# A change to a kernel

A Trainium2 kernel in raw Bass. Each change is traced through the code before it is run; then its result is given, and at the end why.

## The inputs

The reference program's inputs, by name, type and shape:

~~~text
L0_attn_feat_patch: float32 [2, 2048, 256]
L0_attn_ln_w: float32 [256]
L0_attn_ln_b: float32 [256]
L0_attn_in_proj_W: float32 [96, 256]
L0_attn_conv_w: float32 [96, 1, 3]
L0_attn_conv_b: float32 [96]
L0_attn_x_proj_W: float32 [38, 96]
L0_attn_dt_proj_W: float32 [96, 6]
L0_attn_dt_proj_b: float32 [96]
L0_attn_A_log: float32 [96, 16]
L0_attn_D_param: float32 [96]
L0_attn_out_proj_W: float32 [256, 96]
L0_ffn_router_w: float32 [8, 256]
L0_ffn_gate_up_proj: float32 [8, 256, 1024]
L0_ffn_down_proj: float32 [8, 512, 256]
L0_ffn_shared_gate_w: float32 [256, 512]
L0_ffn_shared_up_w: float32 [256, 512]
L0_ffn_shared_down_w: float32 [512, 256]
L0_c: float32 [2, 256]
L0_wmod: float32 [256, 1536]
~~~

## The kernel

This version passes the check below. Parts that the changes do not touch are left out, as marked.

~~~python
import concourse.bass as bass
from concourse import mybir
from contextlib import ExitStack
F32 = mybir.dt.float32
BF16 = mybir.dt.bfloat16
I32 = mybir.dt.int32
ALU = mybir.AluOpType
ACT = mybir.ActivationFunctionType
AX = mybir.AxisListType
P = 128
B, L, D = 2, 2048, 256
DI, NS, RK = 96, 16, 6
E, FF = 8, 512
KD, KF = D // P, FF // P
CH = 512
NC = L // CH
TPC = CH // P
U = B * TPC
NT = B * L // P
# ... lines 20 to 23 left out
RT = NT + E - 1
SR = 3 * B * NS
EW = KD * 2 * FF + KF * D
# ... lines 27 to 29 left out
LAST_SLOTS = FIRST + 3 * (U - 1) + RES + 1
PROJ = {1 + 3 * k: k for k in range(U // 2)}
STATS = 12
CONV, SILU, SPLIT, ABS, LOG_IN, LOG, STEP, STEP_U = 0, 1, 4, 16, 17, 18, 19, 20
ITEM = {2 + 3 * k: k for k in range(5)}
ITEMS = 5
SPLIT_OPS = 7
# ... lines 37 to 43 stand in the diff
        self.eng, self.sem, self.off, self.n = eng, sem, 0, 0
        self.met = None
    def inc(self, ins):
        ins.then_inc(self.sem, 1)
        self.n += 1
        return self.n
    def wait(self, n=None):
        self.eng.wait_ge(self.sem, self.off + (self.n if n is None else n))
        if self.met is not None:
            self.eng.sem_inc(self.met, 1)
    def link(self, ins):
        self.inc(ins)
        self.wait()
# ... lines 57 to 61 left out
def flat(ap):
    return ap.rearrange("p a n -> p (a n)")
def adaln_block(nc, x, lnw, lnb, inW, convw, convb, xW, dtW, dtb, alog, dpar, outW, rW, guW, dnW,
                sgW, suW, sdW, cond, wmod, consts, selc, out):
    ctx = ExitStack()
    with ctx:
        def sb(name, shape, dt=F32):
# ... lines 69 to 76 stand in the diff
        WRh = WR[:, 0:E * EW // 2].bitcast(BF16)
        WRl = WR[:, E * EW // 2:E * EW].bitcast(BF16)
# ... lines 79 to 89 stand in the diff
        aT = sb("aT", [P, 2, 2, KF, P], BF16)
        tmp = sb("tmp", [P, 2, D])
        yb = sb("yb", [P, 2, D])
        h2s = sb("h2s", [P, 2, D])
        st = sb("st", [P, U, 6])
        mv = sb("mv", [P, 2, U, 2])
        rs = sb("rs", [P, 2, U])
        nm = sb("nm", [P, 2, U])
        LG = sb("LG", [P, NT, E])
# ... lines 99 to 107 stand in the diff
            n = 1
            for s in shape:
                n *= s
            ap = WR[:, at[0]:at[0] + n]
            at[0] += n
            if len(shape) == 1:
                return ap
            names = "abcd"[:len(shape)]
            return ap.rearrange(f"p ({' '.join(names)}) -> p {' '.join(names)}",
                                **{k: v for k, v in zip(names, shape)})
        XIN = carve(2, L + 2)
        MODA = carve(B, 3, D)
# ... lines 120 to 141 left out
        spl = carve(2, CH)
# ... lines 143 to 151 left out
        assert at[0] <= E * EW
        at[0] = base_dyn
        z = carve(U, D)
        zT = carve(B, KD, CH)
        cT, scT = carve(KD, B), carve(KD, B)
        cB = carve(KD, B, P)
        assert at[0] <= E * EW
        HF = H[:, TPC:NT // B, :].rearrange("p t d -> p (t d)")
        inR = HF[:, 0:3 * D].rearrange("p (k d) -> p k d", k=3)
        xR = HF[:, 768:768 + 6 * P].rearrange("p (m x d) -> p m x d", m=3, x=2)
        dtR = HF[:, 1536:1536 + 2 * B * RK].rearrange("p (x r) -> p x r", x=2)
        outR = HF[:, 1600:1600 + 3 * KD * P].rearrange("p (k m d) -> p k m d", k=KD, m=3)
# ... lines 164 to 175 stand in the diff
        block = ctx.enter_context(nc.Block())
        def tok(c, u):
            if u < 0:
                c, u = c - 1, u + U
            return (u // TPC) * (NT // B) + c * TPC + u % TPC
        def batch(u):
            return u % U // TPC
        def Rt(c, u):
            return flat(R[:, bass.ds(tok(c, u), 1), :])
        def Ht(c, u):
            return flat(H[:, bass.ds(tok(c, u), 1), :])
# ... lines 187 to 190 left out
        def ww(c, X):
            return flat(H[:, bass.ds(NT // B + c * TPC + X * TPC // 2, TPC // 2), :])
        SLOT = [R[:, b * NT // B:b * NT // B + 2 * TPC, :].rearrange("p t d -> p (t d)") for b in range(B)]
        spill = [nc.dram_tensor(f"spill{b}", [P, 2 * TPC * D], F32, kind="Internal").ap() for b in range(B)]
        LATE = (E - 2) * EW // 2
        STAGES = ((SLOT[0], SLOT[1]),
                  (WR[:, LATE:LATE + KD * 2 * FF], WR[:, LATE + KD * 2 * FF:LATE + EW]),
                  (WR[:, E * EW // 2 + LATE:E * EW // 2 + LATE + KD * 2 * FF],
                   WR[:, E * EW // 2 + LATE + KD * 2 * FF:E * EW]))
        STAGE = [e % 3 for e in range(E - 2)] + [0, 0]
        def raw(e):
# ... lines 202 to 207 stand in the diff
            return W[:, KD * 2 * FF + k * D:KD * 2 * FF + (k + 1) * D]
        SMALL = [0]
        def walk(slot, c, n, slots=NTILE):
            for j in range(slots):
                slot(c, n, j)
        def lead(pro_slot, part):
            for j in range(*((0, 8), (8, 14), (14, PRO_SLOTS))[part]):
# ... lines 215 to 220 stand in the diff
                return None
            return u
        def reused(c, i):
            return not isinstance(c, int) or c >= 1 or i >= 2
        def scanned(c):
            return not isinstance(c, int) or c < NC
        def expert_at(c, j):
            e, r = divmod(j - EXPERTS_FROM, EXPERTS_EVERY)
# ... lines 229 to 238 left out
        def _(sp):
            def small(dst, src):
                sp.dma_start(dst, src).then_inc(S["sm"], 16)
                SMALL[0] += 16
            xv = x.rearrange("b (j p) d -> p b j d", p=P)
            for b in range(B):
                sp.dma_start(R[:, b * NT // B:(b + 1) * NT // B, :], xv[:, b]).then_inc(S["x"], 16)
            sp.dma_start(CST[:, :], consts).then_inc(S["cst"], 16)
            sp.dma_start(SELF[0:SR, :], selc).then_inc(S["cst"], 16)
            sp.dma_start(WM, wmod.rearrange("(k p) n -> p k n", p=P)).then_inc(S["wm"], 16)
            for k in range(KD):
                for b in range(B):
                    sp.dma_start(cT[:, k, b:b + 1], cond[b, k * P:(k + 1) * P].rearrange("(p a) -> p a", a=1)) \
                        .then_inc(S["wm"], 16)
            sp.wait_ge(S["z0"], 1)
# ... lines 254 to 280 left out
            def rows(x_, p0, p1, d0):
# ... lines 282 to 286 left out
                    small(par[p0:p1, x_, 5:6], dpar[d0:d0 + n].rearrange("(p a) -> p a", a=1))
            rows(0, 0, DI, 0)
            rows(0, DI, P, 0)
            rows(1, 0, D1B, D1A)
            rows(1, D1B, P, D1A)
            small(Apar[0:DI, 0:NA], alog)
# ... lines 293 to 300 stand in the diff
                sp.dma_start(wgu(STG, k, 1), suW[k * P:(k + 1) * P, :]).then_inc(S["ws"], 16)
            sp.dma_start(STG[:, KD * 2 * FF:EW].rearrange("p (k n) -> p k n", k=KF),
                         sdW.rearrange("(k p) n -> p k n", p=P)).then_inc(S["ws"], 16)
            sp.wait_ge(S["r3"], 2 * U)
            for b in range(B):
                sp.dma_start(spill[b], SLOT[b]).then_inc(S["spl"], 16)
            sp.wait_ge(S["spl"], 16 * B)
            sp.wait_ge(S["x1"], NT)
            sp.wait_ge(S["st"], NC * NTILE)
            for e in range(E):
                before = [d for d in range(e) if STAGE[d] == STAGE[e]]
                if before:
                    sp.wait_ge(S["wlg"], before[-1] + 1)
                sp.dma_start(raw(e)[0][:, 0:KD * 2 * FF].rearrange("p (k n) -> p k n", k=KD),
                             guW[e].rearrange("(k p) n -> p k n", p=P)).then_inc(landed(e, 0)[0], 16)
                if before:
                    sp.wait_ge(S["wld"], before[-1] + 1)
                sp.dma_start(raw(e)[1][:, 0:KF * D].rearrange("p (k n) -> p k n", k=KF),
                             dnW[e].rearrange("(k p) n -> p k n", p=P)).then_inc(landed(e, 1)[0], 16)
            sp.wait_ge(S["wlg"], E)
# ... lines 321 to 343 stand in the diff
            gp.wait_ge(S["gates"], 1)
            ch.met = S["holdp"]
            b0 = ch.n
            with gp.Fori(0, NC // 2) as c:
                ch.loop(b0, c, 2 * U)
                for u in range(U):
                    gp.wait_ge(S["h1"], c * U + u + 1)
                    gp.sem_inc(S["holdp"], 1)
                    ch.link(nc.gpsimd.tensor_tensor(tmp[:, u % 2, :], Ht(c, u),
                                                    MODA[:, u // TPC, GA, :], ALU.mult))
                    ch.link(nc.gpsimd.tensor_tensor(Rt(c, u), Rt(c, u), tmp[:, u % 2, :], ALU.add))
            ch.end(b0, 2 * U, NC // 2)
            gp.sem_inc(S["r0"], 1)
            def pro_slot(c, n, j):
# ... lines 358 to 361 left out
                if k >= 5 and c is not None:
                    gp.wait_ge(S["st"], c * NTILE + j + 1)
                    gp.sem_inc(S["holdp"], 1)
                src, dst = bc[0:SR, a, :], flat(BsCs[0:SR, bass.ds(n, 1), a, :])
                if k == 0:
                    gp.wait_ge(S["pv"], n * ITEMS + 1 + a)
                    gp.sem_inc(S["holdp"], 1)
# ... lines 369 to 379 left out
                else:
                    T_.tensor_copy(flat(BsCs[2 * q:3 * q, bass.ds(n, 1), a, :]), spl[2 * q:3 * q, 1, :]) \
                        .then_inc(S["bs"], 1)
                    gp.wait_ge(S["bs"], n * 2 + a + 1)
                    gp.sem_inc(S["holdp"], 1)
            def scan_tile(c, i):
                gp.wait_ge(S["sc"], c * NTILE + i + 1)
                gp.wait_ge(S["cs"], c * NTILE + i + 1)
                if reused(c, i):
                    gp.wait_ge(S["y"], c * NTILE + i - 1)
# ... lines 390 to 392 left out
            def ffn_input(f, u):
                q = f * U
                gp.wait_ge(S["n3"], q + u + 1)
                gp.sem_inc(S["holdp"], 1)
                ch.link(nc.gpsimd.tensor_tensor(Ht(f, u), Ht(f, u), MODB[:, batch(u), CB - 3, :], ALU.mult))
                if there(f, u - 2):
                    gp.wait_ge(S["ht"], q + u - 1)
                    gp.sem_inc(S["holdp"], 1)
                nc.gpsimd.tensor_tensor(h2s[:, u % 2, :], Ht(f, u), MODB[:, batch(u), SB - 3, :], ALU.add) \
                    .then_inc(S["h2"], 1)
                gp.wait_ge(S["h2"], q + u + 1)
                gp.sem_inc(S["holdp"], 1)
                nc.gpsimd.tensor_tensor(Ht(f, u), Ht(f, u), MODB[:, batch(u), SB - 3, :], ALU.add) \
                    .then_inc(S["h3"], 1)
            def slot(c, n, j):
# ... lines 408 to 413 left out
                if (e := expert_at(c, j)) is not None:
                    gp.wait_ge(S["wh"], 2 * e + 1)
                    if e >= E - 2:
                        gp.wait_ge(S["wld"], E - 2)
                    lo, hi = e * EW, e * EW + KD * 2 * FF
                    nc.gpsimd.tensor_tensor(WRl[:, lo:hi], raw(e)[0][:, 0:KD * 2 * FF], WRh[:, lo:hi], ALU.subtract) \
                        .then_inc(S["wlg"], 1)
            for part in range(3):
                lead(pro_slot, part)
            walk(slot, 0, 1)
            walk(slot, 1, 2)
            b0, per = ch.n, U + 2 * (SPLIT_OPS - 1)
            with gp.Fori(2, NC - 1) as c:
                ch.loop(b0, c - 2, per)
                walk(slot, c, c + 1)
# ... lines 429 to 448 stand in the diff
            nc.scalar.activation(scT[:, :, :], cT[:, :, :], ACT.Silu).then_inc(S["a0"], 1)
            def root(c, which, rvs, sqs):
                act.wait_ge(S[rvs], c + 1)
                nc.scalar.activation(rs[:, which, :], rs[:, which, :], ACT.Sqrt).then_inc(S[sqs], 1)
            def normed(c, nms):
                act.wait_ge(S[nms], c + 1)
                act.sem_inc(S["holda"], 1)
            def normalise_x(c):
                act.wait_ge(S["nm1"], c * 2 + 2)
                act.sem_inc(S["holda"], 1)
# ... lines 459 to 467 left out
            def front(c):
# ... lines 469 to 476 left out
                act.sem_inc(S["holda"], 1)
# ... lines 478 to 483 left out
            act.wait_ge(S["sm"], SMALL[0])
            nc.scalar.activation(Apar[:, :], Apar[:, :], ACT.Exp).then_inc(S["a0"], 1)
            act.wait_ge(S["m0"], 1)
            act.wait_ge(S["t0"], 1)
# ... lines 488 to 492 left out
            def pro_slot(c, n, j):
                if j == SILU:
                    for X in range(2):
                        act.wait_ge(S["cv"], n * 2 + X + 1)
                        act.sem_inc(S["holda"], 1)
                        nc.scalar.activation(uu(n, X), cv[:, X, :], ACT.Silu, bias=par[:, X, 3:4]).then_inc(S["u"], 1)
                if (k := ITEM.get(j - 1)) is not None:
                    act.wait_ge(S["pi"], n * ITEMS + k + 1)
                    if k < 2:
                        nc.scalar.activation(bc[0:SR, k, :], PS[0:SR, item_bank(c), :], ACT.Copy).then_inc(S["pv"], 1)
                    elif k == 2:
                        nc.scalar.activation(dr[0:B * RK, :], PS[0:B * RK, item_bank(c), :], ACT.Copy).then_inc(S["pv"], 1)
                    else:
                        nc.scalar.activation(vz[:, k - 3, :], PS[:, item_bank(c), :], ACT.Identity, bias=par[:, k - 3, 4:5]) \
                            .then_inc(S["pv"], 1)
                if j == ABS:
                    act.wait_ge(S["pv"], n * ITEMS + ITEMS)
                    for X in range(2):
                        nc.scalar.activation(et[:, X, :], vz[:, X, :], ACT.Abs).then_inc(S["ab"], 1)
                    for X in range(2):
                        act.wait_ge(S["ab"], n * 2 + X + 1)
                        nc.scalar.activation(et[:, X, :], et[:, X, :], ACT.Exp, scale=-1.0).then_inc(S["ex"], 1)
                if j == LOG:
                    for X in range(2):
                        act.wait_ge(S["wl"], n * 2 + X + 1)
                        nc.scalar.activation(cv[:, X, :], cv[:, X, :], ACT.Ln).then_inc(S["sp"], 1)
            def scan_tile(c, i):
# ... lines 520 to 524 left out
                act.sem_inc(S["holda"], 1)
# ... lines 526 to 534 left out
            def ffn_slot(f, j):
                q = f * U
                if (u := tile_at(f, j, HID_HI)) is not None:
                    act.wait_ge(S["atp"], q + u + 1)
                    nc.scalar.activation(flat(aT[:, u % 2, 0, :, :]), PS[:, 6, :], ACT.Copy).then_inc(S["atv"], 1)
                if (u := tile_at(f, j, IN_HI)) is not None:
                    act.wait_ge(S["ht"], q + u + 1)
                    nc.scalar.activation(flat(hT[:, u % 2, 0, :, :]), PS[:, 6, 0:D], ACT.Copy).then_inc(S["htv"], 1)
                if (u := tile_at(f, j, TANH)) is not None:
                    act.wait_ge(S["gg"], q + u + 1)
# ... lines 545 to 555 left out
            def split_expert(e):
                if e >= E - 2:
                    act.wait_ge(S["wlg"], E - 2)
                    act.wait_ge(S["wld"], E - 2)
# ... lines 560 to 562 left out
            def slot(c, n, j):
# ... lines 564 to 573 left out
            act.wait_ge(S["ws"], 16 * (2 * KD + 1))
# ... lines 575 to 577 left out
            act.wait_ge(S["wsl"], 2)
# ... lines 579 to 584 left out
            act.wait_ge(S["s1"], 1)
# ... lines 586 to 588 left out
            for t in range(NT):
                nc.scalar.activation(H[:, t, :], H[:, t, :], ACT.Copy, scale=S1[:, t:t + 1]).then_inc(S["xr"], 1)
            def step5(s, par_):
                if not isinstance(s, int) or s < RT:
                    act.wait_ge(S["ht5"], s + 1)
                    nc.scalar.activation(flat(hT[:, par_, 0, :, :]), PS[:, 2, 0:D], ACT.Copy).then_inc(S["htv5"], 1)
                if not isinstance(s, int) or 1 <= s <= RT:
                    act.wait_ge(S["gu5"], s)
                    nc.scalar.activation(sg[:, 1 - par_, :], PS[:, 4 * (1 - par_), :], ACT.Tanh, scale=0.5) \
                        .then_inc(S["sg5"], 1)
                if not isinstance(s, int) or 2 <= s <= RT + 1:
                    act.wait_ge(S["at5"], s - 1)
                    nc.scalar.activation(flat(aT[:, par_, 0, :, :]), PS[:, 6, :], ACT.Copy).then_inc(S["atv5"], 1)
            for s in range(3):
                step5(s, s % 2)
            with act.Fori(0, (RT - 3) // 2) as k:
                for s in range(2):
# ... lines 606 to 616 stand in the diff
            ch = Chain(v, S["dch"])
            ch.link(V.memset(HF[:, 0:ROWS_END], 0.0))
            ch.link(V.memset(XIN[:, :, :], 0.0))
# ... lines 620 to 626 stand in the diff
                ch.inc(V.bn_stats(stx[:, t, :], R[:, tok(t // U, t % U), :]))
            v.wait_ge(S["a0"], 1)
            V.tensor_copy(cB[:, :, :, :], scT[:, :, :].unsqueeze(3).to_broadcast([P, KD, B, P])).then_inc(S["b0"], 1)
            for t in range(NT):
                ch.wait(n0 + t + 1)
                ch.inc(V.bn_aggr(mvx[:, t, :], stx[:, t, :]))
            ch.wait()
            ch.link(V.tensor_scalar(rsx[:, :], mvx[:, :, 1], EPS, None, ALU.add))
            V.reciprocal(rsx[:, :], rsx[:, :]).then_inc(S["rv1"], 1)
            v.wait_ge(S["cst"], 32)
# ... lines 637 to 653 left out
            def norm_in(c):
                V.tensor_copy(rs[:, 0, :], rsx[:, bass.ds(c * U, U)]).then_inc(S["nm1"], 1)
                V.tensor_copy(nm[:, 0, :], nmx[:, bass.ds(c * U, U)]).then_inc(S["nm1"], 1)
            def modulate(c):
# ... lines 658 to 661 left out
                for u in range(U):
                    ch.wait(n0 + u + 1)
                    V.tensor_tensor(Ht(c, u), Ht(c, u), MODA[:, u // TPC, SA, :], ALU.add).then_inc(S["h1"], 1)
            def stats_h(c):
# ... lines 666 to 668 left out
                if ch.met is not None:
                    v.sem_inc(S["holdv"], 1)
# ... lines 671 to 692 left out
            v.sem_inc(S["mev"], 1)
            modulate(0)
            norm_in(1)
            v.wait_ge(S["t0"], 1)
# ... lines 697 to 712 left out
            v.sem_inc(S["e0"], 1)
# ... lines 714 to 719 left out
            v.sem_inc(S["m1"], 1)
# ... lines 721 to 730 left out
            v.sem_inc(S["gates"], 1)
            stats_h(0)
            ch.met = S["holdv"]
            b0, per = ch.n, 2 * U + 1 + U
# ... lines 735 to 741 left out
            def pro_slot(c, n, j):
                if j in (CONV, CONV + 1):
# ... lines 744 to 747 left out
                    V.scalar_tensor_tensor(cv[:, X, :], XIN[:, X, bass.ds(n * CH + 2, CH)], par[:, X, 2:3],
                                           cv[:, X, :], ALU.mult, ALU.add).then_inc(S["cv"], 1)
                if j == ABS:
                    v.wait_ge(S["pv"], n * ITEMS + ITEMS)
                    for X in range(2):
                        V.tensor_scalar(dl(n, X), vz[:, X, :], 0.0, None, ALU.max).then_inc(S["mx"], 1)
                if j == LOG_IN:
                    for X in range(2):
                        v.wait_ge(S["ex"], n * 2 + X + 1)
                        ch.link(V.tensor_scalar(cv[:, X, :], et[:, X, :], 1.0, None, ALU.add))
                        V.scalar_tensor_tensor(et[:, X, :], cv[:, X, :], -1.0, et[:, X, :], ALU.add, ALU.subtract) \
                            .then_inc(S["wl"], 1)
# ... lines 760 to 775 left out
            def scan_tile(c, i):
# ... lines 777 to 783 left out
                V.tensor_tensor_scan(hs[:, i % 2, :], dA[:, i % 2, :], PS[:, i % 2, :], state[:, i:i + 1],
                                     ALU.mult, ALU.add).then_inc(S["sc"], 1)
                if i == NA:
                    y_out(c, 0)
            def proj_slot(c, f, j):
                if j == 0:
                    y_out(f, 1)
                if (k := proj_in(c, j)) is not None:
                    bank = proj_bank(c, k)
                    v.wait_ge(S["o"], f * U + 2 * k + 2)
                    for u in (2 * k, 2 * k + 1):
                        ch.link(V.tensor_tensor(yb[:, u % 2, :], PS[:, bank, (u % 2) * D:(u % 2 + 1) * D],
                                                MODA[:, u // TPC, GA, :], ALU.mult))
                        V.tensor_tensor(Rt(f, u), Rt(f, u), yb[:, u % 2, :], ALU.add).then_inc(S["x1"], 1)
                if j == STATS:
# ... lines 799 to 802 left out
                    v.sem_inc(S["holdv"], 1)
# ... lines 804 to 807 left out
            def ffn_slot(f, j):
                q = f * U
                if (u := tile_at(f, j, HID_HI)) is not None:
                    v.wait_ge(S["atv"], q + u + 1)
                    V.tensor_tensor(flat(aT[:, u % 2, 1, :, :]), PS[:, 6, :], flat(aT[:, u % 2, 0, :, :]),
                                    ALU.subtract).then_inc(S["atl"], 1)
                if (u := tile_at(f, j, IN_HI)) is not None:
                    v.wait_ge(S["htv"], q + u + 1)
                    V.tensor_tensor(flat(hT[:, u % 2, 1, :, :]), PS[:, 6, 0:D], flat(hT[:, u % 2, 0, :, :]),
                                    ALU.subtract).then_inc(S["htl"], 1)
                if (u := tile_at(f, j, HID)) is not None:
                    v.wait_ge(S["rt"], q + u + 1)
                    V.tensor_copy(flat(LG[:, bass.ds(tok(f, u), 1), :]), PS[:, 7, 0:E]).then_inc(S["lgc"], 1)
# ... lines 821 to 824 left out
                    V.tensor_tensor(av[:, p, :], av[:, p, :], PS[:, 4, :], ALU.mult).then_inc(S["a"], 1)
                if (u := tile_at(f, j, RES)) is not None:
                    v.wait_ge(S["y3"], q + u + 1)
                    ch.link(V.tensor_tensor(tmp[:, u % 2, :], PS[:, 7, D:2 * D], MODB[:, batch(u), GB - 3, :], ALU.mult))
                    V.tensor_tensor(Rt(f, u), Rt(f, u), tmp[:, u % 2, :], ALU.add).then_inc(S["r3"], 1)
            def low_parts(lo, hi, src, n, half):
                V.scalar_tensor_tensor(lo, src, 0.5 if half else 1.0, hi, ALU.mult, ALU.subtract).then_inc(S[n], 1)
            def split_expert(e):
                v.wait_ge(S["wh"], 2 * e + 2)
                if e >= E - 2:
                    v.wait_ge(S["wlg"], E - 2)
                lo, hi = e * EW + KD * 2 * FF, (e + 1) * EW
                low_parts(WRl[:, lo:hi], WRh[:, lo:hi], raw(e)[1][:, 0:KF * D], "wld", True)
            def slot(c, n, j):
# ... lines 839 to 842 left out
                if isinstance(c, int) and c == 0 and j < U * (NC - NC // 2):
                    late, u = NC // 2 + j // U, j % U
                    ch.link(V.tensor_tensor(yb[:, j % 2, :], Ht(late, u), MODA[:, u // TPC, GA, :], ALU.mult))
                    V.tensor_tensor(Rt(late, u), Rt(late, u), yb[:, j % 2, :], ALU.add).then_inc(S["r0l"], 1)
# ... lines 847 to 857 left out
            v.wait_ge(S["wsh"], 2)
# ... lines 859 to 862 left out
            v.wait_ge(S["wsl"], 2)
            walk(slot, 0, 1)
            walk(slot, 1, 2)
            b0 = ch.n
# ... lines 867 to 876 left out
            oh = flat(sg[:, :, :])[:, 0:NT * E].rearrange("p (t e) -> p t e", e=E)
            eq = flat(sg[:, :, :])[:, NT * E:2 * NT * E].rearrange("p (t e) -> p t e", e=E)
            rk = flat(av[:, :, :])[:, 0:NT * E].rearrange("p (t e) -> p t e", e=E)
            cum = flat(av[:, :, :])[:, NT * E:2 * NT * E].rearrange("p (e t) -> p e t", e=E)
            scr = h2s[:, :, :].rearrange("p a d -> p (a d)")
# ... lines 882 to 884 left out
            v.sem_inc(S["s1"], 1)
            mx = yb[:, 0, 0:NT]
# ... lines 887 to 894 left out
            v.sem_inc(S["oh"], 1)
            v.wait_ge(S["rk"], 1)
# ... lines 897 to 904 left out
            nti = yb[:, 0, 64:64 + E]
            ends = yb[:, 0, 80:80 + E]
            offs = yb[:, 0, 96:96 + E]
            ch.link(V.tensor_tensor(cmp_, inc_[:, :, NT - 1:NT].to_broadcast([P, E, NT]), jrow, ALU.is_gt))
            ch.link(V.tensor_reduce(nti, cmp_, axis=AX.X, op=ALU.add))
            ch.link(V.tensor_tensor_scan(ends, one[:, 0:E], nti, 0.0, ALU.mult, ALU.add))
            ch.link(V.tensor_tensor(offs, ends, nti, ALU.subtract))
            ch.link(V.tensor_scalar(offs, offs, float(P), None, ALU.mult))
            ch.link(V.tensor_tensor(inc_, inc_, cum, ALU.subtract))
            ch.link(V.tensor_tensor(inc_, inc_, offs.unsqueeze(2).to_broadcast([P, E, NT]), ALU.add))
            ch.link(V.tensor_tensor(rk, rk, inc_.rearrange("p e t -> p t e"), ALU.add))
# ... lines 916 to 921 stand in the diff
            for e in range(1, E - 1):
                ch.link(V.tensor_scalar(et_, jtile, ends[:, e:e + 1], None, ALU.is_ge))
# ... lines 924 to 929 stand in the diff
                    V.tensor_tensor(flat(hT[:, par_, 1, :, :]), PS[:, 2, 0:D], flat(hT[:, par_, 0, :, :]),
                                    ALU.subtract).then_inc(S["htl5"], 1)
                if not isinstance(s, int) or 1 <= s <= RT:
                    p = 1 - par_
                    v.wait_ge(S["sg5"], s)
                    ch.link(V.scalar_tensor_tensor(av[:, p, :], sg[:, p, :], 1.0, PS[:, 4 * p + 1, :], ALU.add, ALU.mult))
                    V.tensor_tensor(av[:, p, :], av[:, p, :], PS[:, 4 * p, :], ALU.mult).then_inc(S["a5"], 1)
                if not isinstance(s, int) or 2 <= s <= RT + 1:
                    v.wait_ge(S["atv5"], s - 1)
                    V.tensor_tensor(flat(aT[:, par_, 1, :, :]), PS[:, 6, :], flat(aT[:, par_, 0, :, :]),
                                    ALU.subtract).then_inc(S["atl5"], 1)
                if not isinstance(s, int) or s >= 3:
                    q = 1 - par_
                    v.wait_ge(S["y5"], s - 2)
                    if not isinstance(s, int) or s >= 5:
                        v.wait_ge(S[f"ysd{q}"], (s - 3) // 2 * 16 if isinstance(s, int) else ysw[0])
                    V.tensor_copy(yb[:, q, :], PS[:, 3, 0:D]).then_inc(S["yb5"], 1)
            ysw = [None]
            for s in range(5):
                step5(s, s % 2)
            b0 = ch.n
            with v.Fori(0, (RT - 5) // 2) as k:
                ch.loop(b0, k, 2)
                for s in range(2):
                    ysw[0] = k * 16 + 16
                    step5(k * 2 + (5 + s), (5 + s) % 2)
# ... lines 956 to 967 stand in the diff
            pe.wait_ge(S["cst"], 32)
            pe.wait_ge(S["b0"], 1)
            for b in range(B):
                for j in range(3):
                    for k in range(KD):
                        last = T.matmul(PS[:, 3 * b + j, :], cB[:, k, b, :], WM[:, k, j * CH:(j + 1) * CH],
                                        start=(k == 0), stop=(k == KD - 1))
            last.then_inc(S["m0"], 1)
            pe.wait_ge(S["mev"], 1)
            pe.wait_ge(S["sm"], SMALL[0])
            pe.wait_ge(S["z0"], 1)
# ... lines 979 to 992 left out
            for k in range(KD):
                last = T.transpose(PS[:, 5, (2 + k) * P:(2 + k) * P + E], rR[0:E, k * P:(k + 1) * P], ident[0:E, 0:E])
            last.then_inc(S["t0"], 1)
            pe.wait_ge(S["e0"], 1)
            for X, ms in ((0, (0, 1)), (1, (2,))):
                j, n = 0, len(ms) * KD
                for m in ms:
                    for k in range(KD):
                        last = T.matmul(PS[:, 7, X:X + 1], winT[:, m, k, :], lnbc[:, k:k + 1],
                                        start=(j == 0), stop=(j == n - 1))
                        j += 1
            last.then_inc(S["w0"], 1)
            pe.wait_ge(S["m1"], 1)
            def front(c):
                for u in range(U):
                    b, i = u // TPC, u % TPC
                    pe.wait_ge(S["z1"], c * U + u + 1)
                    for k in range(KD):
                        last = T.transpose(PS[:, KD * b + k, i * P:(i + 1) * P], z[:, u, k * P:(k + 1) * P], ident)
                    last.then_inc(S["zt"], 1)
                pe.wait_ge(S["zev"], c * B + B)
                for X, ops in ((0, ((0, 0), (1, 1))), (1, ((2, 1),))):
                    j, n = 0, len(ops) * KD
                    for m, b in ops:
                        for k in range(KD):
                            last = T.matmul(PS[:, 4 + X, :], winT[:, m, k, :], zT[:, b, k, :],
                                            start=(j == 0), stop=(j == n - 1))
                            j += 1
                last.then_inc(S["xin"], 1)
            with pe.Fori(0, NC - 1) as c:
                front(c)
            def pro_slot(c, n, j):
                if (k := ITEM.get(j)) is None:
                    return
                if not isinstance(n, int) or n * ITEMS + k >= 1:
                    pe.wait_ge(S["pv"], n * ITEMS + k)
# ... lines 1029 to 1033 left out
                if k < 3:
# ... lines 1035 to 1037 left out
                    for X in range(2):
                        last = T.matmul(PS[0:r, item_bank(c), :], w[:, X, :], uu(n, X), start=(X == 0), stop=(X == 1))
                else:
                    last = T.matmul(PS[:, item_bank(c), :], wdtT[0:B * RK, k - 3, :], dr[0:B * RK, :], start=True, stop=True)
                last.then_inc(S["pi"], 1)
# ... lines 1043 to 1073 left out
            def proj_pair(c, f, k):
# ... lines 1075 to 1077 left out
                for u in (2 * k, 2 * k + 1):
                    b, i = u // TPC, u % TPC
                    o = PS[:, bank, (u % 2) * D:(u % 2 + 1) * D]
                    if b == 0:
                        last = T.matmul(o, ysb[:, 0, i * P:(i + 1) * P], woutT[:, 0, :], start=True, stop=True)
                    else:
                        T.matmul(o, ysb[:, 0, i * P:(i + 1) * P], woutT[:, 1, :], start=True, stop=False)
                        last = T.matmul(o, ysb[:, 1, i * P:(i + 1) * P], woutT[:, 2, :], start=False, stop=True)
                    last.then_inc(S["o"], 1)
            def proj_slot(c, f, n, j):
                if (k := PROJ.get(j)) is not None:
                    if k == 0:
                        if n is not None:
                            pe.wait_ge(S["pv"], n * ITEMS)
                    elif n is not None:
                        pe.wait_ge(S["pv"], n * ITEMS + k)
# ... lines 1094 to 1098 left out
            def transposes(bank, src, sname):
                for k in range(KD):
                    last = T.transpose(PS[:, bank, k * P:(k + 1) * P], src[:, k * P:(k + 1) * P], ident)
                last.then_inc(S[sname], 1)
            def product(o, n, lhs, wh, wl):
                for k in range(n):
                    T.matmul(o, lhs[:, 0, k, :], wh(k), start=(k == 0), stop=False)
                    T.matmul(o, lhs[:, 0, k, :], wl(k), start=False, stop=False)
                    last = T.matmul(o, lhs[:, 1, k, :], wh(k), start=False, stop=(k == n - 1))
                return last
            def a_transposes(p, sname):
                for k in range(KF):
                    last = T.transpose(PS[:, 6, k * P:(k + 1) * P], av[:, p, k * P:(k + 1) * P], ident)
                last.then_inc(S[sname], 1)
            def router(p):
                for m in range(KD * 4):
                    last = T.matmul(PS[:, 7, 0:E], hT[:, p, m // 2 % 2, m // 4, :], wrp[:, m % 2, m // 4, :],
                                    start=(m == 0), stop=(m == KD * 4 - 1))
                last.then_inc(S["rt"], 1)
            def ffn_slot(c, f, n, j):
                q = f * U
                if (u := tile_at(f, j, IN_T)) is not None:
                    pe.wait_ge(S["h2"], q + u + 1)
                    if there(f, u - 2):
                        pe.wait_ge(S["atl"], q + u - 1)
                    elif there(f, u - 1):
                        pe.wait_ge(S["htl"], q + u)
                    transposes(6, h2s[:, u % 2, :], "ht")
                if (u := tile_at(f, j, UP)) is not None:
                    if n is not None and j - 1 in ITEM:
                        pe.wait_ge(S["pv"], n * ITEMS + ITEM[j - 1] + 1)
# ... lines 1130 to 1138 left out
                if (u := tile_at(f, j, GATE)) is not None:
                    pe.wait_ge(S["htl"], q + u + 1)
                    if there(f, u - 1):
                        pe.wait_ge(S["a"], q + u)
                    product(PS[:, 4, :], KD, hT[:, u % 2], lambda k: wgu(WSh, k, 0), lambda k: wgu(WSl, k, 0)) \
                        .then_inc(S["gg"], 1)
                if (u := tile_at(f, j, HID_T)) is not None:
                    pe.wait_ge(S["a"], q + u + 1)
                    if there(f, u + 1):
                        pe.wait_ge(S["htl"], q + u + 2)
                    else:
                        pe.wait_ge(S["atl"], q + u)
                    a_transposes(u % 2, "atp")
                if (u := tile_at(f, j, DOWN)) is not None:
                    pe.wait_ge(S["atl"], q + u + 1)
# ... lines 1154 to 1159 left out
            def slot(c, n, j):
# ... lines 1161 to 1179 left out
            walk(slot, 0, 1)
            pe.wait_ge(S["wsl"], 2)
            walk(slot, 1, 2)
            with pe.Fori(2, NC - 1) as c:
                walk(slot, c, c + 1)
            walk(slot, NC - 1, None)
            walk(slot, NC, None, LAST_SLOTS)
            pe.wait_ge(S["oh"], 1)
# ... lines 1188 to 1193 stand in the diff
            def part(W, e, lo, n):
                return W[:, bass.ds(e * EW + lo, n)]
            def step5(s, par_, k2):
                if not isinstance(s, int) or s < RT:
                    pe.wait_ge(S[f"xt{par_}"], k2 * 16 + 16)
                    if not isinstance(s, int) or s >= 1:
                        pe.wait_ge(S["htl5"], s)
                    transposes(2, tmp[:, par_, :], "ht5")
                if not isinstance(s, int) or 1 <= s <= RT:
                    p = 1 - par_
                    e = pe.value_load(eidi[0:1, bass.ds(s - 1, 1)], min_val=0, max_val=E - 1)
                    pe.wait_ge(S["htl5"], s)
                    if not isinstance(s, int) or s >= 3:
                        pe.wait_ge(S["a5"], s - 2)
                    for half in range(2):
                        last = product(PS[:, 4 * p + half, :], KD, hT[:, p],
                                       lambda k: part(WRh, e, k * 2 * FF + half * FF, FF),
                                       lambda k: part(WRl, e, k * 2 * FF + half * FF, FF))
                    last.then_inc(S["gu5"], 1)
                if not isinstance(s, int) or 2 <= s <= RT + 1:
                    pe.wait_ge(S["a5"], s - 1)
                    if not isinstance(s, int) or s >= 3:
                        pe.wait_ge(S["atl5"], s - 2)
                    a_transposes(par_, "at5")
                if not isinstance(s, int) or s >= 3:
                    e = pe.value_load(eidi[0:1, bass.ds(s - 3, 1)], min_val=0, max_val=E - 1)
                    pe.wait_ge(S["atl5"], s - 2)
                    if not isinstance(s, int) or s >= 4:
                        pe.wait_ge(S["yb5"], s - 3)
                    product(PS[:, 3, 0:D], KF, aT[:, 1 - par_], lambda k: part(WRh, e, KD * 2 * FF + k * D, D),
                            lambda k: part(WRl, e, KD * 2 * FF + k * D, D)).then_inc(S["y5"], 1)
# ... lines 1225 to 1229 left out
            for s in range(RT - 1, RT + 3):
                step5(s, s % 2, s // 2)
_INS = ["L0_attn_feat_patch", "L0_attn_ln_w", "L0_attn_ln_b", "L0_attn_in_proj_W", "L0_attn_conv_w", "L0_attn_conv_b",
        "L0_attn_x_proj_W", "L0_attn_dt_proj_W", "L0_attn_dt_proj_b", "L0_attn_A_log", "L0_attn_D_param",
        "L0_attn_out_proj_W", "L0_ffn_router_w", "L0_ffn_gate_up_proj", "L0_ffn_down_proj", "L0_ffn_shared_gate_w",
        "L0_ffn_shared_up_w", "L0_ffn_shared_down_w", "L0_c", "L0_wmod"]
def _consts():
    import numpy as np
    ident = np.eye(P, dtype=np.float32)
# ... lines 1239 to 1245 stand in the diff
        sel[:, 1, n, n, DI:P] = 1
    for m in range(NB):
        sel[:, 1, m, NA + m, 0:D1B] = 1
        sel[:, 1, m + NB, NA + m, D1B:P] = 1
    return np.ascontiguousarray(cst), sel.reshape(SR, NTILE * P)
def kernel(**inputs):
    import numpy as np
# ... lines 1253 to 1255 left out
    arrays = {f"in_{n}": np.ascontiguousarray(inputs[n]) for n in _INS}
# ... lines 1257 to 1262 left out
~~~

## The check

Each version is built for the chip and then run in the instruction-level simulator with its race detector on. The run must end, and the outputs must be finite and agree with the reference within bounds. A version can fail by a data race, a semaphore race, a deadlock, NaN or inf, wrong values, a read of memory that it has not written, or a refusal by the build. The simulator fills memory that was never written with NaN and refuses most reads of bytes that still belong to an earlier tile.

## Change 1, to the kernel above

~~~diff
--- before.py
+++ after.py
@@ -37,7 +37,9 @@
 PRO_SLOTS = STEP_U + 1
 assert NTILE == 3 * U
 EXPERTS_FROM, EXPERTS_EVERY = 5, 3
-GS = 8
+GT = 4
+NG = NT // GT
+ON_POOL = (1, 4)
 SA, CA, GA, SB, CB, GB = range(6)
 class Chain:
     def __init__(self, eng, sem):
@@ -69,8 +71,8 @@
             return ctx.enter_context(nc.sbuf_tensor(name, shape, dt))
         def sem(name):
             return ctx.enter_context(nc.semaphore(name))
-        xs = nc.dram_tensor("xs_sorted", [RT * P, D], F32, kind="Internal").ap()
-        ys = nc.dram_tensor("ys_sorted", [RT * P, D], F32, kind="Internal").ap()
+        xs = nc.dram_tensor("xs", [NT * P, D], F32, kind="Internal").ap()
+        ys = nc.dram_tensor("ys", [(NT + 1) * P, D], F32, kind="Internal").ap()
         R = sb("R", [P, NT, D])
         H = sb("H", [P, NT, D])
         WR = sb("WR", [P, E * EW])
@@ -79,11 +81,16 @@
         WSh = sb("WSh", [P, EW], BF16)
         WSl = sb("WSl", [P, EW], BF16)
         MODB = sb("MODB", [P, B, 3, D])
-        CST = sb("CST", [P, 2 * P + E * NT + RT])
+        CST = sb("CST", [P, 3 * P + E * NT + RT + NT + 2])
         ident = CST[:, 0:P]
         ltri = CST[:, P:2 * P]
         jrow = CST[:, 2 * P:2 * P + E * NT].rearrange("p (e j) -> p e j", e=E)
         jtile = CST[:, 2 * P + E * NT:2 * P + E * NT + RT]
+        CST2 = CST[:, 2 * P + E * NT + RT:]
+        jcol = CST2[:, 0:P]
+        jtok = CST2[:, P:P + NT]
+        prow = CST2[:, P + NT:P + NT + 1]
+        trash = CST2[:, P + NT + 1:P + NT + 2]
         hT = sb("hT", [P, 2, 2, KD, P], BF16)
         sg = sb("sg", [P, 2, FF])
         av = sb("av", [P, 2, FF])
@@ -99,9 +106,12 @@
         wrT = sb("wrT", [P, KD, E])
         wrp = sb("wrp", [P, 2, KD, E], BF16)
         posi = sb("posi", [P, NT], I32)
+        ptile = sb("ptile", [P, NT], I32)
+        prowi = sb("prowi", [P, NT], I32)
+        idin = sb("idin", [P, RT], I32)
+        idout = sb("idout", [P, RT], I32)
         eidi = sb("eidi", [P, RT], I32)
         S1 = sb("S1", [P, NT])
-        zero = sb("zero", [P, D])
         one = sb("one", [P, P])
         at = [0]
         def carve(*shape):
@@ -164,12 +174,12 @@
         rR = HF[:, 2368:2368 + D]
         ROWS_END = 2368 + D
         PS = ctx.enter_context(nc.psum_tensor("PS", [P, 8, CH], F32))
-        names = ("z0 r0l mev gates ex wl ab rt holda holdv holdp x sm wt wm cst ws wr xsz "
+        names = ("z0 xsd ids hot tk finp r0l mev gates ex wl ab rt holda holdv holdp x sm wt wm cst ws wr xsz "
                  "d0 dch ach pch a0 t0 e0 w0 b0 m0 m1 "
                  "rv1 sq1 nm1 n1 h1 rv2 sq2 nm2 z1 zt zev xin xev "
                  "cv u dbc drr zz sp r1 dlt bs bb cb da cs sc g st y ye o x1 r0 "
                  "rv3 sq3 nm3 n3 h2 h3 ht htv gu sgs a atp atv y3 r3 lgc "
-                 "oh rk pos s1 xr scd xt0 xt1 ht5 htv5 gu5 sg5 a5 at5 atv5 y5 yb5 ysd0 ysd1 fin od").split() + [f"gt{i}" for i in range(GS)] + "pi pv mx gg atl htl atl5 htl5 st00 st01 st10 st11 st20 st21 wh wlg wld wsh wsl spl rld".split()
+                 "oh rk pos s1 xr scd xt0 xt1 ht5 htv5 gu5 sg5 a5 at5 atv5 y5 yb5 ysd0 ysd1 fin od").split() + [f"gt{i}" for i in range(NG)] + "pi pv mx gg atl htl atl5 htl5 st00 st01 st10 st11 st20 st21 wh wlg wld wsh wsl spl rld".split()
         S = {n: sem("s_" + n) for n in names}
         WM = H[:, NT - KD * 3 * 2:NT, :].rearrange("p (k t) d -> p k (t d)", k=KD)
         SELF = WR[:, base_dyn:base_dyn + NTILE * P]
@@ -202,6 +212,10 @@
             return STAGES[STAGE[e]]
         def landed(e, part):
             return S[f"st{STAGE[e]}{part}"], 16 * STAGE[:e + 1].count(STAGE[e])
+        hot_tile = WSl[:, 0:NT * 2 * RT].rearrange("p (t m r) -> p t m r", t=NT, m=2)
+        IN_WSH = EW // P
+        hot_rows = ((0, WSh[:, :].rearrange("p (t r) -> p t r", r=P)),
+                    (IN_WSH, aT[:, :, :, :, :].rearrange("p a b k r -> p (a b k) r")[:, 0:NT - IN_WSH, :]))
         def wgu(W, k, half):
             return W[:, k * 2 * FF + half * FF:k * 2 * FF + (half + 1) * FF]
         def wdn(W, k):
@@ -215,6 +229,14 @@
                 pro_slot(None, 0, j)
         def item_bank(c):
             return 5 if c is not None else 6
+        def last_sum(eng, ops, ch, groups, done):
+            eng.wait_ge(S["rld"], 16 * B)
+            for g in groups:
+                eng.wait_ge(S[f"gt{g}"], 16)
+                b, rows = g * GT * B // NT, slice(g * GT, (g + 1) * GT)
+                gb = MODB[:, b:b + 1, GB - 3, :].to_broadcast([P, GT, D])
+                ch.link(ops.tensor_tensor(H[:, rows, :], H[:, rows, :], gb, ALU.mult))
+                ops.tensor_tensor(R[:, rows, :], R[:, rows, :], H[:, rows, :], ALU.add).then_inc(S[done], 1)
         def tile_at(f, j, after):
             u, r = divmod(j - FIRST - after, 3)
             if r != 0 or u >= U or not there(f, u):
@@ -293,8 +315,6 @@
             small(Apar[DI:P, 0:NA], alog[0:D1A, :])
             small(Apar[0:D1B, NA:NTILE], alog[D1A:DI, 0:NB])
             small(Apar[D1B:P, NA:NTILE], alog[D1A:DI, NB:NS])
-            for t in range(RT):
-                sp.dma_start(xs[t * P:(t + 1) * P, :], zero[:, :]).then_inc(S["xsz"], 16)
             sp.wait_ge(S["xev"], 2 * NC)
             for k in range(KD):
                 sp.dma_start(wgu(STG, k, 0), sgW[k * P:(k + 1) * P, :]).then_inc(S["ws"], 16)
@@ -321,23 +341,16 @@
             sp.wait_ge(S["wld"], E)
             for b in range(B):
                 sp.dma_start(SLOT[b], spill[b]).then_inc(S["rld"], 16)
-            sp.wait_ge(S["scd"], 16 * NT)
-            def load(t, slot):
-                sp.dma_start(tmp[:, slot, :], xs[bass.ds(t * P, P), :]).then_inc(S[f"xt{slot}"], 16)
-            def store(t, slot):
-                sp.wait_ge(S["yb5"], t + 1)
-                sp.dma_start(ys[bass.ds(t * P, P), :], yb[:, slot, :]).then_inc(S[f"ysd{slot}"], 16)
-            for t in range(5):
-                if t >= 2:
-                    sp.wait_ge(S["ht5"], t - 1)
-                load(t, t % 2)
-            with sp.Fori(0, (RT - 5) // 2) as k:
-                for s in range(2):
-                    sp.wait_ge(S["ht5"], k * 2 + (4 + s))
-                    load(k * 2 + (5 + s), (5 + s) % 2)
-                    store(k * 2 + s, s)
-            for t in range(RT - 5, RT):
-                store(t, t % 2)
+            def group(dram, g):
+                return dram[g * GT * P:(g + 1) * GT * P, :].rearrange("(t p) d -> p t d", p=P)
+            for g in range(NG):
+                sp.wait_ge(S["xr"], (g + 1) * GT)
+                sp.dma_start(group(xs, g), H[:, g * GT:(g + 1) * GT, :]).then_inc(S["xsd"], 16)
+            sp.wait_ge(S["xsd"], 16 * NG)
+            sp.wait_ge(S["ysd0"], 16 * ((RT + 1) // 2))
+            sp.wait_ge(S["ysd1"], 16 * (RT // 2))
+            for g in range(NG):
+                sp.dma_start(H[:, g * GT:(g + 1) * GT, :], group(ys, g)).then_inc(S[f"gt{g}"], 16)
         @block.gpsimd
         def _(gp):
             ch = Chain(gp, S["pch"])
@@ -429,20 +442,27 @@
             ch.end(b0, per, NC - 3)
             walk(slot, NC - 1, None)
             walk(slot, NC, None, LAST_SLOTS)
-            gp.wait_ge(S["pos"], 1)
-            gp.wait_ge(S["xsz"], 16 * RT)
-            for t in range(NT):
-                gp.wait_ge(S["xr"], t + 1)
-                gp.indirect_dma_start(out=xs[:, :], out_offset=bass.IndirectOffsetOnAxis(ap=posi[:, t:t + 1], axis=0),
-                                      in_=H[:, t, :], in_offset=None).then_inc(S["scd"], 16)
-            gp.wait_ge(S["ysd0"], 16 * ((RT + 1) // 2))
-            gp.wait_ge(S["ysd1"], 16 * (RT // 2))
-            for t in range(NT):
-                if t >= GS:
-                    gp.wait_ge(S[f"gt{t % GS}"], 16 * (t // GS))
-                gp.indirect_dma_start(out=H[:, t, :], out_offset=None, in_=ys[:, :],
-                                      in_offset=bass.IndirectOffsetOnAxis(ap=posi[:, t:t + 1], axis=0)) \
-                    .then_inc(S[f"gt{t % GS}"], 16)
+            gp.wait_ge(S["ids"], 1)
+            gp.wait_ge(S["xsd"], 16 * NG)
+            def gather(t):
+                gp.indirect_dma_start(out=tmp[:, t % 2, :], out_offset=None, in_=xs[:, :],
+                                      in_offset=bass.IndirectOffsetOnAxis(ap=idin[:, t:t + 1], axis=0)) \
+                    .then_inc(S[f"xt{t % 2}"], 16)
+            def scatter(t):
+                gp.wait_ge(S["yb5"], t + 1)
+                if t >= 1:
+                    gp.wait_ge(S[f"ysd{(t - 1) % 2}"], 16 * ((t - 1) // 2 + 1))
+                gp.indirect_dma_start(out=ys[:, :], out_offset=bass.IndirectOffsetOnAxis(ap=idout[:, t:t + 1], axis=0),
+                                      in_=yb[:, t % 2, :], in_offset=None).then_inc(S[f"ysd{t % 2}"], 16)
+            for t in range(RT):
+                if t >= 2:
+                    gp.wait_ge(S["ht5"], t - 1)
+                gather(t)
+                if t >= 5:
+                    scatter(t - 5)
+            for t in range(RT - 5, RT):
+                scatter(t)
+            last_sum(gp, nc.gpsimd, ch, ON_POOL, "finp")
         @block.scalar
         def _(act):
             act.wait_ge(S["wm"], 16 * 5)
@@ -606,11 +626,16 @@
                     step5(k * 2 + (3 + s), (3 + s) % 2)
             for s in range(RT, RT + 3):
                 step5(s, s % 2)
-            for t in range(NT):
-                act.wait_ge(S["fin"], t + 1)
-                act.dma_start(out[t // (NT // B), (t % (NT // B)) * P:(t % (NT // B) + 1) * P, :], R[:, t, :]) \
-                    .then_inc(S["od"], 16)
-            act.wait_ge(S["od"], 16 * NT)
+            for g in range(NG):
+                on_pool = sum(h in ON_POOL for h in range(g + 1))
+                if g in ON_POOL:
+                    act.wait_ge(S["finp"], on_pool)
+                else:
+                    act.wait_ge(S["fin"], g + 1 - on_pool)
+                b, l = divmod(g * GT * P, L)
+                act.dma_start(out[b, l:l + GT * P, :].rearrange("(t p) d -> p t d", p=P),
+                              R[:, g * GT:(g + 1) * GT, :]).then_inc(S["od"], 16)
+            act.wait_ge(S["od"], 16 * NG)
         @block.vector
         def _(v):
             V = nc.vector
@@ -620,7 +645,7 @@
             ch.inc(V.memset(state[:, :], 0.0))
             ch.inc(V.memset(one[:, :], 1.0))
             ch.link(V.memset(par[:, :, :], 0.0))
-            V.memset(zero[:, :], 0.0).then_inc(S["z0"], 1)
+            v.sem_inc(S["z0"], 1)
             v.wait_ge(S["x"], 16 * B)
             n0 = ch.n
             for t in range(NT):
@@ -916,6 +941,20 @@
             ch.link(V.tensor_tensor(rk, rk, oh, ALU.mult))
             ch.link(V.tensor_reduce(mx, rk, axis=AX.X, op=ALU.add))
             ch.link(V.tensor_copy(posi[:, :], mx))
+            ch.inc(V.tensor_scalar(ptile[:, :], posi[:, :], 7, None, ALU.logical_shift_right))
+            ch.link(V.tensor_scalar(prowi[:, :], posi[:, :], P - 1, None, ALU.bitwise_and))
+            tl, row = tmp[:, 0, 0:NT], tmp[:, 1, 0:NT]
+            ch.inc(V.tensor_copy(tl, ptile[:, :]))
+            ch.link(V.tensor_copy(row, prowi[:, :]))
+            ch.link(V.tensor_tensor(hot_tile[:, :, 1, :], tl.unsqueeze(2).to_broadcast([P, NT, RT]),
+                                    jtile.unsqueeze(1).to_broadcast([P, NT, RT]), ALU.is_equal))
+            ch.link(V.tensor_tensor(hot_tile[:, :, 0, :], hot_tile[:, :, 1, :],
+                                    jtok.unsqueeze(2).to_broadcast([P, NT, RT]), ALU.mult))
+            ch.link(V.tensor_scalar(hot_tile[:, :, 1, :], hot_tile[:, :, 1, :], prow, None, ALU.mult))
+            for t0, hot in hot_rows:
+                n = hot.shape[1]
+                V.tensor_tensor(hot, row[:, t0:t0 + n].unsqueeze(2).to_broadcast([P, n, P]),
+                                jcol.unsqueeze(1).to_broadcast([P, n, P]), ALU.is_equal).then_inc(S["hot"], 1)
             ef = yb[:, 1, 0:RT]
             et_ = yb[:, 1, 64:64 + RT]
             ch.link(V.tensor_scalar(ef, jtile, ends[:, 0:1], None, ALU.is_ge))
@@ -924,6 +963,16 @@
                 ch.link(V.tensor_tensor(ef, ef, et_, ALU.add))
             ch.link(V.tensor_copy(eidi[:, :], ef))
             v.sem_inc(S["pos"], 1)
+            v.wait_ge(S["tk"], 1)
+            who, flag, place = scr[:, 0:2 * RT], scr[:, 128:128 + RT], scr[:, 192:192 + RT]
+            ch.link(V.tensor_copy(who, PS[:, 2, 0:2 * RT]))
+            ch.inc(V.tensor_scalar(flag, who[:, 0:RT], 0.0, trash, ALU.is_equal, ALU.mult))
+            ch.link(V.scalar_tensor_tensor(place, who[:, 0:RT], float(P), who[:, RT:2 * RT], ALU.mult, ALU.add))
+            ch.inc(V.scalar_tensor_tensor(flag, place, float(-P), flag, ALU.add, ALU.add))
+            ch.link(V.tensor_scalar(place, place, float(-P), 0.0, ALU.add, ALU.max))
+            ch.inc(V.tensor_copy(idin[:, :], place))
+            ch.link(V.tensor_copy(idout[:, :], flag))
+            v.sem_inc(S["ids"], 1)
             def step5(s, par_):
                 if not isinstance(s, int) or s < RT:
                     v.wait_ge(S["htv5"], s + 1)
@@ -956,12 +1005,7 @@
             ch.end(b0, 2, (RT - 5) // 2)
             for s in range(RT, RT + 3):
                 step5(s, s % 2)
-            v.wait_ge(S["rld"], 16 * B)
-            b0 = ch.n
-            for t in range(NT):
-                v.wait_ge(S[f"gt{t % GS}"], 16 * (t // GS + 1))
-                ch.link(V.tensor_tensor(H[:, t, :], H[:, t, :], MODB[:, t // (NT // B), GB - 3, :], ALU.mult))
-                V.tensor_tensor(R[:, t, :], R[:, t, :], H[:, t, :], ALU.add).then_inc(S["fin"], 1)
+            last_sum(v, V, ch, [g for g in range(NG) if g not in ON_POOL], "fin")
         @block.tensor
         def _(pe):
             T = nc.tensor
@@ -1188,6 +1232,13 @@
             oh = flat(sg[:, :, :])[:, 0:NT * E]
             T.matmul(PS[:, 0, 0:NT * E], ltri, oh, start=True, stop=True)
             T.matmul(PS[:, 1, 0:NT * E], one[:, :], oh, start=True, stop=True).then_inc(S["rk"], 1)
+            for t0, hot in hot_rows:
+                pe.wait_ge(S["hot"], 1 + (t0 > 0))
+                for i in range(hot.shape[1]):
+                    t = t0 + i
+                    last = T.matmul(PS[:, 2, 0:2 * RT], hot[:, i, :], hot_tile[:, t, :, :].rearrange("p m r -> p (m r)"),
+                                    start=(t == 0), stop=(t == NT - 1))
+            last.then_inc(S["tk"], 1)
             pe.wait_ge(S["pos"], 1)
             pe.wait_ge(S["wlg"], E)
             pe.wait_ge(S["wld"], E)
@@ -1239,7 +1290,10 @@
     ltri = np.triu(np.ones((P, P), np.float32), 1)
     jrow = np.broadcast_to(np.tile(np.arange(NT, dtype=np.float32) * P, E), (P, E * NT))
     jtile = np.broadcast_to(np.arange(RT, dtype=np.float32), (P, RT))
-    cst = np.concatenate([ident, ltri, jrow, jtile], 1)
+    jcol = np.broadcast_to(np.arange(P, dtype=np.float32), (P, P))
+    jtok = np.broadcast_to(np.arange(1, NT + 1, dtype=np.float32), (P, NT))
+    prow = np.arange(P, dtype=np.float32).reshape(P, 1)
+    cst = np.concatenate([ident, ltri, jrow, jtile, jcol, jtok, prow, prow + NT * P + P], 1)
     sel = np.zeros((3, B, NS, NTILE, P), np.float32)
     for n in range(NA):
         sel[:, 0, n, n, 0:DI] = 1
~~~

### Trace

1. Diff in order.
- Constants: `GS` goes; `GT = 4`, `NG = NT // GT` (NT = 2·2048/128 = 32, so NG = 8) and `ON_POOL = (1, 4)` come.
- DRAM: `xs` becomes [4096, 256]; `ys` becomes [33·128, 256] = [4224, 256].
- `CST` gets 162 more columns, with views `jcol`, `jtok`, `prow`, `trash`.
- New `ptile`, `prowi`, `idin`, `idout`; `zero` goes. New semaphores `xsd ids hot tk finp`; `gt0..gt7` stay eight.
- Views: `hot_tile` over `WSl`, `hot_rows` over `WSh` and `aT`. New helper `last_sum`.
- SP: zero fill and per-tile load/store go; group stores of `H` and group loads of `ys` come.
- Pool: scatter to sorted order becomes gather from `xs`, scatter to `ys`, then part of the sum.
- ACT: eight group output stores.
- Vector: `z0` is a bare increment; the inverse permutation is built; the sum is shared.
- PE: 32 matmuls into bank 2. `_consts`: four new pieces.

2. Space. Bytes per partition: R and H 65536; WR 98304 (163840); WSh and WSl 12288 (176128); MODB 6144 (182272); CST 713·4 = 2852 (185124); hT 2048, sg 4096, av 4096, aT 4096 (199460); tmp, yb, h2s 6144 (205604); st, mv, rs, nm 448 (206052); LG 1024 (207076); wrT and wrp 128; posi, ptile, prowi 384; idin, idout, eidi 468; S1 128; one 512: total 208696. The Trainium skill gives about 208 KiB usable, so about 4,100 bytes remain before padding; the growth is 192 bytes. Semaphores: the names add up to 135, below the 256 on the core, of which some are reserved. It fits.

3. View sizes. EW = 2·2·512 + 4·256 = 3072. `hot_tile` takes 32·2·39 = 2496 columns. `IN_WSH` = 24 rows of 128 in `WSh`; `aT` has 16 rows and `[0:8]` is taken, i.e. `aT[:, 0]`. 24 + 8 = 32. `CST2` is 128 + 32 + 1 + 1 = 162 columns, in the order of the `concatenate`. All agree.

4. Does removing `V.memset(zero...)` lose the meaning of `z0`? Before `v.sem_inc(S["z0"], 1)` stands `ch.link(V.memset(par...))`, which waits for the whole chain count, so the earlier memsets of `HF`, `XIN`, `state` and `one` have completed. A sequencer increment after that wait is sound. `zero` was the source only of the removed fill, as far as printed.

5. Are the reused weights free when Vector writes them? `WSh`, `WSl` and `aT` were read by PE in the shared FFN. Vector's last `v.wait_ge(S["y3"], q + u + 1)` is met only after the last down product; the skill states MATMULs complete in program order. So all gate, up and down reads have ended before `hot_tile` is written. `tmp` was last read by Vector itself, on the same FIFO engine and followed by many completed links.

6. Inverse permutation. `posi` is linked before the shift and mask. Both are 32-bit integer ops, and 7 and `P - 1` are Python integers; raw-bit mode takes the immediate as a bit pattern. How the builder encodes an integer immediate is not printed; a small risk. `tl` and `row` are written with one `inc` and one `link`, and the link waits for both. `hot_tile` plane 1 is the tile one-hot, plane 0 is that times t+1, then plane 1 is scaled by p. Each is linked. Values are at most 127, exact in bf16.

7. PE: `pe.wait_ge(S["hot"], 1 + (t0 > 0))`: 1 for t 0..23, 2 for t 24..31. Vector makes the two increments in order, and the first hot's wait also follows every `hot_tile` link. Each matmul is [128,128] by [128,78] bf16 into fp32 `PS[:, 2, 0:78]`, `start` at t = 0 only, `stop` at t = 31; one group in one bank. Every target (row, tile) has at most one token, so the sums are exact.

8. Could bank 2 still be in use? Some users of it in the scan are left out. PE waits for `oh` first, which Vector raises after the last residuals, and ACT then works on `S1` and `H` only before its `step5`. The next writer of bank 2 is `transposes(2, tmp..., "ht5")`, behind `xt0`, which is behind `ids`, which follows the linked copy `who`. No collision is visible.

9. Index values. Filled slot: place = (t+1)·128 + p, so `idin` = `idout` = t·128 + p. Empty: place 0, `idin` = max(−128, 0) = 0, `flag` = p + 4096 + 128, `idout` = 4096 + p ≤ 4223. Both lie inside the tensors; the trash rows are unique within one scatter. All 4096 ordinary rows are written exactly once over the scatters. `who` (0:78), `flag` (128:167) and `place` (192:231) do not overlap in `scr`.
Does `ch.link(V.tensor_scalar(place, place, ...))` overwrite `place` under the preceding unlinked `flag` op? That is a write after read on one engine with no wait between the two; the hazard that the skill measures is read after write. The link then covers both before `idin` and `idout` read. It likely closes.

10. Deadlock between `pos`, `tk` and `ids`? Vector raises `hot` twice, then `pos`, then waits `tk`. PE does the `tk` matmuls before it waits `pos`. `ids` comes from Vector and Pool waits on it. No cycle.

11. Staging to `xs`. SP waits `xr` ≥ 4, 8, ..., 32; ACT makes 32 increments on completion. Pool waits `xsd` 128 = 16·8, the full total, so partial counts do not matter. SP waits the same before it later overwrites `H`. The waits on `xsz` and `scd` left together with their producers.

12. Gather loop, RT = 39. t = 0, 1 gather into `tmp` 0 and 1; the hot ops' reads of `row` ended before `tk`, hence before `ids`. t = 2 waits `ht5` ≥ 1, so tile 0 is transposed before slot 0 is refilled. t = 5 waits `ht5` ≥ 4, gathers 5, then scatter 0 waits `yb5` ≥ 1. t = 20: `ht5` ≥ 19, scatter 15. t = 38: `ht5` ≥ 37, scatter 33; then 34..38. PE at step t−2 transposes first; step t−3 ends on `yb5` ≥ t−6, and the scatters up to t−6 are already issued. No cycle. Each `xt` slot has one DMA in flight, as PE's wait precedes the `ht5` that allows the next.

13. Scatters. Scatter t waits for t−1's full `ysd`, so repeated trash rows never overlap in flight. Vector at step s waits `ysd` at (s−3)//2·16 before reusing yb: s = 5 gives 16, tile 0 out of slot 0. Even tiles 20, odd 19; SP waits 16·20 and 16·19. Then `ys` rows 0..4095 are fully written before the group loads.

14. Final sum. Each `gt{g}` gets 16 once. Batch b = g·4·2//32 = g//4. `H` and `R` slices are [128, 4, 256], `gb` broadcasts [128, 1, 256]; all SBUF, legal on Pool. Pool's rows are 4..7 and 16..19, both inside the restored `SLOT`s (0..7, 16..23), guarded by `rld` 32. The product is linked before the add, and each Pool core reads its own partitions. Pool's chain may also bump `holdp`; no printed line waits on that.

15. Output counts: g = 1 waits `finp` 1, g = 4 waits 2; g = 0, 2, 3, 5, 6, 7 wait `fin` 1, 2, 3, 4, 5, 6. Vector makes six increments, Pool two, in that order. l = 0, 512, 1024, 1536 per batch; `od` totals 128. Correct.

16. No fault is found. The riskiest new access is the gather through `idin` into `tmp`, closed by `gp.wait_ge(S["ids"], 1)` behind the linked copies and by the `ht5` wait. What remains open is the integer immediates and the unseen users of bank 2. The forecast is a pass.

Verdict before the run: it passes the check (chance of passing: 82 in 100).

### Result

The version passed the check.

## Why change 1 passed

A near version failed with a data race:

~~~text
RaceCondition: Single-core race (core 0)
WRITE(ys) without proper synchronization with prior op WRITE(ys) that updates s_ysd0 to 64, but this WRITE only waited on s_ysd0 >= 48. Both are SDMA packets (numbered per (queue, engine) ring, over the whole run, in the order their producers registered them): prior is packet #18 on SWDGE queue 0 (qPoolDynamic) engine 8; current is packet #20 on SWDGE queue 0 (qPoolDynamic) engine 8: same ring (engine 8), but no packet from #18 up to (not including) #20 carries DMB or WB, and a bit on the later packet itself orders nothing before it. Remedy: DMB or WB on the earlier packet (or one between them [cut]
[cut]
~~~

From that version to this one:

~~~diff
--- before.py
+++ after.py
@@ -451,4 +451,6 @@
             def scatter(t):
                 gp.wait_ge(S["yb5"], t + 1)
+                if t >= 1:
+                    gp.wait_ge(S[f"ysd{(t - 1) % 2}"], 16 * ((t - 1) // 2 + 1))
                 gp.indirect_dma_start(out=ys[:, :], out_offset=bass.IndirectOffsetOnAxis(ap=idout[:, t:t + 1], axis=0),
                                       in_=yb[:, t % 2, :], in_offset=None).then_inc(S[f"ysd{t % 2}"], 16)
~~~

The easiest place to break was the scatter into `ys`. An empty slot gets `idout` = 4096 + p, so two tiles with the same empty row p both write one trash row. Within one scatter those rows differ; between scatters they can repeat.

`gp.wait_ge(S["yb5"], t + 1)` does not order two neighbouring scatters. Vector's wait before tile t's copy into `yb` covers only scatter t−2, which shared the slot. The near version had only this. Its message names a prior `ys` write that brings `s_ysd0` to 64: the fourth even scatter, t = 6. The later write, likely t = 7, had learned only `s_ysd0` >= 48, from the copy of tile 6. The shared bytes are likely trash rows, because ordinary rows are named once.

The added `gp.wait_ge(S[f"ysd{(t - 1) % 2}"], 16 * ((t - 1) // 2 + 1))` gives `ysd0` >= 64 at t = 7. Each scatter follows the last one's full completion, so the chain orders them all. The Trainium skill's DMA page states the rule, and the message agrees: one ring does not order two writes; the completion semaphore does.

The printed group loads read rows 0 to 4095, so trash rows are not loaded back. The race's effect on a chip was not run.

The trace in hindsight. The forecast was right. Step 13 decided it: "Scatter t waits for t−1's full `ysd`, so repeated trash rows never overlap in flight." That is the wait the near version lacked. Step 9 supplied the reason, trash rows unique only within one scatter. Step 16 ranked the gather through `idin` as the riskiest access, while the near run failed at the scatter. Steps 6 and 8 left doubts: the integer immediates and the left-out users of bank 2. The pass settles both for the build and simulator run only, not for the chip. Step 8 rested partly on left-out lines.

To carry over. When tiles are scattered by index with a shared trash area for empty slots, check that each scatter waits for the full completion count of the previous one, since a wait that only frees the double-buffered source leaves neighbouring scatters unordered.
